# A change to a kernel

A Trainium2 kernel in raw Bass. Each change is traced through the code before it is run; then its result is given, and at the end why.

## The inputs

From the reference program:

~~~python
kernel_name = 'mk_gps_d1_gnn_r8_54e721'
~~~

The reference program's inputs, by name, type and shape:

~~~text
x: float32 [6250, 256]
src: int32 [100000]
dst: int32 [100000]
L0_gnn_Wq: float32 [256, 256]
L0_gnn_bq: float32 [256]
L0_gnn_Wk: float32 [256, 256]
L0_gnn_bk: float32 [256]
L0_gnn_Wv: float32 [256, 256]
L0_gnn_bv: float32 [256]
L0_gnn_Wskip: float32 [256, 256]
L0_gnn_bskip: float32 [256]
L0_gnn_ln1_g: float32 [256]
L0_gnn_ln1_b: float32 [256]
L0_gnn_W1: float32 [256, 1024]
L0_gnn_b1: float32 [1024]
L0_gnn_W2: float32 [1024, 256]
L0_gnn_b2: float32 [256]
L0_gnn_ln2_g: float32 [256]
L0_gnn_ln2_b: float32 [256]
L0_mix_Wqkv: float32 [256, 768]
L0_mix_Wout: float32 [256, 256]
L0_mix_gamma: float32 [256]
L0_ffn_router_w: float32 [8, 256]
L0_ffn_w1: float32 [8, 256, 256]
L0_ffn_b1: float32 [8, 256]
L0_ffn_w2: float32 [8, 256, 256]
L0_ffn_b2: float32 [8, 256]
~~~

## The kernel

This version passes the check below. Parts that the changes do not touch are left out, as marked.

~~~python
import concourse.bass as bass
from concourse import mybir
from contextlib import ExitStack
F32 = mybir.dt.float32
BF16 = mybir.dt.bfloat16
I32 = mybir.dt.int32
U32 = mybir.dt.uint32
ALU = mybir.AluOpType
ACT = mybir.ActivationFunctionType
AX = mybir.AxisListType.X
N, D = 6250, 256
E = 100000
P = 125
NT = N // P
EG = 2 * P
NG = E // EG
H, HD = 4, D // 4
# ... lines 18 to 22 left out
NGR = NT // 2
# ... lines 24 to 29 left out
SPC = 8
NCH = 57
NSTEP = NCH * SPC
T = 2 * SPC
R = H * T
VH = HD + 1
SLOT = H * VH
RING = 3
# ... lines 38 to 40 left out
def ds(start, size):
    return bass.ds(start, size)
def wait(eng, sem, value):
    if isinstance(value, int) and value <= 0:
        return
    eng.wait_ge(sem, value)
# ... lines 47 to 58 left out
def rsqrt_newton(dve, cnt, var, half, y, t):
    yi, ti = y.bitcast(I32), t.bitcast(I32)
    cnt.chain(dve.tensor_scalar(t, var, EPS, None, ALU.add))
    cnt.mark(dve.tensor_scalar(half, t, -0.5, None, ALU.mult))
    cnt.chain(dve.tensor_scalar(yi, ti, 1, None, ALU.arith_shift_right))
    cnt.chain(dve.tensor_scalar(yi, yi, -1, MAGIC, ALU.mult, ALU.add))
    for _ in range(3):
        cnt.chain(dve.tensor_tensor(t, y, y, ALU.mult))
        cnt.chain(dve.tensor_tensor(t, t, half, ALU.mult))
        cnt.chain(dve.scalar_tensor_tensor(y, t, 1.5, y, ALU.add, ALU.mult))
# ... lines 69 to 91 left out
class Consts:
    def __init__(self, ctx, nc):
# ... lines 94 to 99 left out
        self.slots = sb("slots", [P, NT + 1, SLOT])
        self.mixmat = sb("mixmat", [128, KC, D])
def node_phase(nc, c, x, w, kv_d, s1_d, qm_d):
    with ExitStack() as ctx:
# ... lines 104 to 113 left out
        kmix = sb("kmix", [P, NT, D])
        vmix = sb("vmix", [P, NT, KC, 129])
# ... lines 116 to 123 left out
        st = sb("st", [P, 6])
# ... lines 125 to 168 left out
        last_k = NT // 2 - 1
# ... lines 170 to 178 left out
        def _(sp):
# ... lines 180 to 184 left out
            def load(k, b):
                wait(sp, s_xn, 2 * k + b - 1 if not isinstance(k, int) or k else 0)
                sp.dma_start(xt[:, b, :], x[ds((2 * k + b) * P, P), :]).then_inc(s_x[b], 16)
            def store(k, b):
# ... lines 189 to 191 left out
                sp.dma_start(kv_d[ds(n * P, P), :], kv[:, b, :]).then_inc(s_kvo[b], 16)
                sp.dma_start(s1_d[ds(n * P, P), :], s1[:, b, :]).then_inc(s_s1o[b], 16)
                sp.wait_ge(s_qm, n + 1)
                sp.dma_start(qm_d[ds(n * P, P), :], qm[:, b, :]).then_inc(s_qmo[b], 16)
# ... lines 196 to 208 left out
            for s in (s_kvo, s_s1o, s_qmo):
                for b in range(2):
                    sp.wait_ge(s[b], 16 * (NT // 2))
        @block.vector
        def _(dve):
            def norm(k, b):
# ... lines 215 to 217 left out
                cnt.chain(dve.bn_stats(st[:, :], xt[:, b, :]))
                hold(dve, cell[:, :])
                cnt.chain(dve.bn_aggr(mv[:, :], st[:, :]))
# ... lines 221 to 228 left out
            def tile(k, b):
# ... lines 230 to 233 left out
                dve.tensor_tensor(c.slots[:, ds(n + 1, 1), 0:D].rearrange("p a d -> p (a d)"),
                                  pqk[0:P, 0:D], bias[:, 0, :], ALU.add)
                if again:
                    dve.wait_ge(s_kvo[b], 16 * k)
                dve.tensor_tensor(kv[:, b, 0:D], pqk[0:P, D:2 * D], bias[:, 1, :], ALU.add).then_inc(s_qk, 1)
                dve.wait_ge(s_g[1], n + 1)
                dve.tensor_tensor(kv[:, b, D:2 * D], pvs[0:P, 0:D], bias[:, 2, :], ALU.add)
# ... lines 241 to 243 left out
                dve.tensor_tensor(s1[:, b, :], pvs[0:P, D:2 * D], xnb[:, b, :], ALU.add).then_inc(s_vs, 1)
                if not (isinstance(k, int) and n == NT - 1):
# ... lines 246 to 260 left out
                cnt.chain(dve.tensor_reduce(hm[:, 1, :], e3, AX, ALU.add))
# ... lines 262 to 275 left out
            def shift(k, b):
                n = 2 * k + b
                wait(dve, s_cx, n - 1 if not isinstance(k, int) or k else 0)
                dve.tensor_tensor(ek[:, b, :], kmix[:, ds(n, 1), :].rearrange("p a d -> p (a d)"), mb[:, :],
                                  ALU.subtract).then_inc(s_ks, 1)
            tiles(dve, shift)
            dve.wait_ge(s_cx, NT)
# ... lines 283 to 292 left out
        def _(pool):
            pool.memset(vmix[:, :, :, 128:129], 1.0).then_inc(s_one, 1)
            pool.wait_ge(s_b, 64)
            def tile(k, b):
# ... lines 297 to 301 left out
                pool.tensor_tensor(xnb[:, b, :], xn[:, b, :], bias[:, 3, :], ALU.add).then_inc(s_xnb, 1)
# ... lines 303 to 310 left out
        def _(act):
            def tile(k, b):
# ... lines 313 to 316 left out
                act.activation(xnT[:, b, :, :], pT[:, 0:2 * P].rearrange("p (c n) -> p c n", c=KC),
                               ACT.Copy).then_inc(s_Tc, 1)
                act.wait_ge(s_eqr, n + 1)
                act.activation(eq[:, b, :], eq[:, b, :], ACT.Exp).then_inc(s_eq, 1)
                act.wait_ge(s_g[2], n + 1)
                act.activation(kmix[:, ds(n, 1), :].rearrange("p a d -> p (a d)"), pmqk[0:P, D:2 * D],
                               ACT.Copy).then_inc(s_km, 1)
                act.wait_ge(s_g[3], n + 1)
                act.activation(vmix[:, ds(n, 1), :, 0:128].rearrange("p a c d -> p (a c) d"),
                               pmv[0:P, 0:D].rearrange("p (c d) -> p c d", c=KC), ACT.Copy).then_inc(s_vm, 1)
            tiles(act, tile)
            def keyexp(k, b):
                act.wait_ge(s_ks, 2 * k + b + 1)
                act.activation(ek[:, b, :], ek[:, b, :], ACT.Exp).then_inc(s_ek, 1)
            tiles(act, keyexp)
        @block.tensor
        def _(pe):
            def turn(n, b):
                pe.wait_ge(s_xn, n + 1)
                wait(pe, s_Tc, n)
# ... lines 337 to 340 left out
            def project(n, b, g, out, weights, freed):
                for s in freed:
                    wait(pe, s, n)
# ... lines 344 to 346 left out
            def tile(k, b, turns=True):
# ... lines 348 to 350 left out
                project(n, b, 1, pvs[0:P, :], lambda cc: wg[:, cc, 2 * D:4 * D], [s_vs])
                if not (isinstance(k, int) and n == NT - 1):
                    turn(n + 1, 1 - b)
                project(n, b, 2, pmqk[0:P, :], lambda cc: wm[:, cc, 0:2 * D], [s_eqr, s_km])
                project(n, b, 3, pmv[0:P, 0:D], lambda cc: wm[:, cc, 2 * D:3 * D], [s_vm])
            pe.wait_ge(s_w, 16 * 6)
            turn(0, 0)
            tiles(pe, tile)
            pe.wait_ge(s_rm, NT)
            pe.wait_ge(s_Tc, NT)
            for cc in range(KC):
                t = pe.transpose(pT[:, cc * P:(cc + 1) * P], rmax[:, cc * 128:(cc + 1) * 128], c.ident[0:P, 0:P])
            t.then_inc(s_rT, 1)
            pe.wait_ge(s_mc, 1)
            pe.wait_ge(s_vm, NT)
            for cc in range(KC):
                t = pe.transpose(pmv[0:1, cc * 128:(cc + 1) * 128], mcol[:, cc:cc + 1], c.ident[:, :])
            t.then_inc(s_mrT, 1)
            pe.wait_ge(s_mr, 1)
            pe.wait_ge(s_vs, NT)
            pe.matmul(pvs[0:P, 0:D], c.ones[0:1, 0:P], mrow[:, :], start=True, stop=True).then_inc(s_mbT, 1)
            pe.wait_ge(s_one, 1)
            def context(k, b):
                n = 2 * k + b
                pe.wait_ge(s_ek, n + 1)
                for cc in range(KC):
                    m = pe.matmul(pcx[cc][:, 0:129], ek[:, b, cc * 128:(cc + 1) * 128],
                                  vmix[:, ds(n, 1), cc, :].rearrange("p a d -> p (a d)"),
                                  start=isinstance(k, int) and n == 0, stop=isinstance(k, int) and n == NT - 1)
                m.then_inc(s_cx, 1)
            tiles(pe, context)
            pe.wait_ge(s_cn, KC)
            for cc in range(KC):
                t = pe.transpose(pT[:, cc * 128:(cc + 1) * 128], cxn[:, cc, :], c.ident[:, :])
            t.then_inc(s_cT, 1)
            pe.wait_ge(s_cTc, 1)
            for cc in range(KC):
                m = pe.matmul(pqk[:, cc * D:(cc + 1) * D], cxT[:, cc, :], wo[:, cc, :], start=True, stop=True)
            m.then_inc(s_mm, 1)
class Chunk:
    def __init__(self, i, off):
        self.i, self.off = i, off
        self.c, self.ring, self.turn = RING * i + off, off % RING, i + off // RING
    def plus(self, k):
# ... lines 395 to 407 stand in the diff
        def sb(name, shape, dt=F32):
            return ctx.enter_context(nc.sbuf_tensor("e_" + name, shape, dt))
        self.src = sb("src", [P, 2 * NSTEP], I32)
        self.row = sb("row", [P, 2 * NSTEP])
        self.breaks = sb("breaks", [P, 2, 2 * NSTEP], BF16)
        self.mask = sb("mask", [P, 2 * NSTEP], BF16)
        self.keep = sb("keep", [P, NSTEP])
        self.tile = sb("tile", [1, NSTEP], I32)
def step_tables(nc, c, st, src, dst):
    with ExitStack() as ctx:
        def sb(name, shape, dt=F32):
            return ctx.enter_context(nc.sbuf_tensor("t_" + name, shape, dt))
        def sem(name):
            return ctx.enter_context(nc.semaphore("t_" + name))
        raw = sb("raw", [GP, 4, GC, EG], I32)
        val = sb("val", [GP, 4, GC, EG])
        thr = sb("thr", [GP, NT - 1])
        steps = sb("steps", [128, NSTEP])
        le = sb("le", [GP, GC, NT - 1])
        gid = sb("gid", [GP, GC])
        last = sb("last", [GP, GC])
        past = sb("past", [GP, GC, NSTEP])
        gq = sb("gq", [128, NSTEP])
        nq = sb("nq", [128, NSTEP])
        pick = sb("pick", [GP, GC, NSTEP])
        m2 = sb("m2", [P, 2, 2 * NSTEP])
        ps = [ctx.enter_context(nc.psum_tensor(f"t_ps{k}", [128, 512], F32)) for k in range(8)]
        s_set, s_in, s_io = sem("set"), sem("in"), sem("iota")
        s_v, s_past, s_cnt, s_pick, s_got = sem("link"), sem("past"), sem("cnt"), sem("pick"), sem("got")
        block = ctx.enter_context(nc.Block())
        @block.gpsimd
        def _(pool):
            pool.iota(gid[:, :], pattern=[[GP, GC]], base=0, channel_multiplier=1,
                      allow_small_or_imprecise_dtypes=True).then_inc(s_io, 1)
            pool.iota(steps[:, :], pattern=[[1, NSTEP]], base=0, channel_multiplier=0,
                      allow_small_or_imprecise_dtypes=True).then_inc(s_io, 1)
            pool.iota(thr[:, :], pattern=[[P, NT - 1]], base=P, channel_multiplier=0,
                      allow_small_or_imprecise_dtypes=True).then_inc(s_io, 1)
        @block.sync
        def _(sp):
            groups = dst.rearrange("(c g e) -> g c e", g=GP, e=EG)
            rows = dst.rearrange("(g e) -> g e", e=EG)
            sp.dma_start(raw[:, 0, :, :], groups).then_inc(s_in, 16)
# ... lines 451 to 461 left out
        def _(dve):
# ... lines 463 to 474 left out
            cnt.chain(dve.tensor_reduce(last[:, :], le[:, :, :], AX, ALU.add))
            cnt.chain(dve.tensor_tensor(last[:, :], last[:, :], gid[:, :], ALU.add))
# ... lines 477 to 488 left out
            for j in range(2):
                dve.tensor_copy(pair(st.src[:, :])[:, :, j], ps[2 + j][0:P, 0:NSTEP])
                cnt.mark(dve.scalar_tensor_tensor(pair(st.row[:, :])[:, :, j], nq[0:P, :], -float(P),
                                                  ps[j][0:P, 0:NSTEP], ALU.mult, ALU.add))
                for f in range(2):
                    dve.tensor_scalar(pair(st.breaks[:, f, :])[:, :, j], ps[4 + 2 * f + j][0:P, 0:NSTEP],
                                      NEG, None, ALU.mult)
            dve.wait_ge(s_v, cnt.at)
            cnt.mark(dve.tensor_scalar(m2[:, 0, :], st.row[:, :], 0.0, NEG, ALU.is_lt, ALU.mult))
            cnt.chain(dve.tensor_scalar(m2[:, 1, :], st.row[:, :], float(P - 1), NEG, ALU.is_gt, ALU.mult))
            dve.tensor_tensor(st.mask[:, :], m2[:, 0, :], m2[:, 1, :], ALU.add)
            cnt.chain(dve.tensor_scalar(nq[:, :], nq[:, :], float(NT - 1), None, ALU.min))
            dve.tensor_copy(st.tile[:, :], nq[0:1, :])
            dve.memset(st.keep[:, 0:1], 0.0)
            dve.tensor_tensor(st.keep[:, 1:NSTEP], nq[0:P, 1:NSTEP], nq[0:P, 0:NSTEP - 1], ALU.is_equal)
# ... lines 504 to 516 left out
def edge_phase(nc, c, st, kv_d):
    with ExitStack() as ctx:
# ... lines 519 to 524 left out
        kv = sb("kv", [P, RING, SPC, 2, 2 * D])
        idx = sb("idx", [P, RING, T], I32)
        oh = sb("oh", [P, RING, SPC, 2, P])
        ohT = sb("ohT", [P, 2, 2, P])
        prod = sb("prod", [P, 2, D])
        score = sb("score", [P, RING, H, T])
# ... lines 531 to 537 left out
        seg = sb("seg", [R, P])
        ex = sb("ex", [P, RING, H, T])
        row = sb("rows", [1, 6, H, T + 1])
        before = sb("before", [1, 2, H, T])
        fix = sb("fix", [1, 3, H])
        scale = sb("scale", [P, H])
# ... lines 544 to 555 left out
        exT = pX[0:P, 0:R]
        cinT = [pS[0:R, 500 + k:501 + k] for k in range(2)]
        growT = pX[0:P, 136:136 + H]
        RF0, RF1, RFO, RB0, RB1, RBO = range(6)
        s_gath = [[sem(f"rows_in{r}_{s}") for s in range(SPC)] for r in range(RING)]
        names = ("idx_staged", "gather_go", "onehot", "onehotT_psum", "onehotT", "query_rows", "prod", "scored",
                 "masked", "marks", "scoreT", "marksT", "fwd_own", "ends", "fwd_rows", "fwd_carry", "bwd_own",
                 "starts", "bwd_rows", "bwd_carry", "segmax", "shifted", "exped", "maxrow", "exT", "ex",
                 "fixarg", "fixexp", "fixrow", "fixcol", "scale", "rescaled", "weighted", "summed", "added", "link", "turn_go")
        S = {n: sem(n) for n in names}
        block = ctx.enter_context(nc.Block())
        @block.gpsimd
        def _(pool):
            def gather(k):
                for s in range(SPC):
                    free = (k.c - RING) * SPC + s + 1
                    if s == 0:
                        wait(pool, S["weighted"], free)
                        pool.tensor_copy(idx[:, k.ring, :], st.src[:, ds(k.c * T, T)]).then_inc(S["idx_staged"], 1)
                        pool.wait_ge(S["idx_staged"], k.c + 1)
                    else:
                        wait(pool, S["weighted"], free)
                    pool.sem_inc(S["gather_go"], 1)
                    for j in range(2):
                        pool.indirect_dma_start(
                            out=kv[:, k.ring, s, j, :], out_offset=None, in_=kv_d[:, :],
                            in_offset=bass.IndirectOffsetOnAxis(ap=idx[:, k.ring, 2 * s + j:2 * s + j + 1], axis=0)
                        ).then_inc(s_gath[k.ring][s], 16)
            for k in range(RING):
                gather(Chunk(0, k))
            with pool.Fori(1, NCH // RING) as i:
                for u in range(RING):
                    gather(Chunk(i, u))
        @block.vector
        def _(dve):
            cnt = Count(dve, S["link"])
            for a in (RF0, RF1, RB0, RB1):
                cnt.mark(dve.memset(row[:, a, :, :], NEG))
            dve.wait_ge(S["link"], cnt.at)
            def onehot(k, s):
                wait(dve, S["summed"], (k.c - RING) * SPC + s + 1)
                for j in range(2):
                    m = dve.tensor_scalar(oh[:, k.ring, s, j, :], c.iota[0:P, 0:P],
                                          st.row[:, ds((k.c * SPC + s) * 2 + j, 1)], None, ALU.is_equal)
                m.then_inc(S["onehot"], 1)
            def score_step(k, s):
                q = k.c * SPC + s
                dve.wait_ge(S["query_rows"], q + 1)
                dve.wait_ge(s_gath[k.ring][s], 32 * k.turn + 32)
                dve.tensor_tensor(prod[:, :, :], pq[s % 2][0:P, :].rearrange("p (j d) -> p j d", j=2),
                                  kv[:, k.ring, s, :, 0:D], ALU.mult).then_inc(S["prod"], 1)
                dve.wait_ge(S["prod"], q + 1)
                dve.tensor_reduce(score[:, k.ring, :, 2 * s:2 * s + 2].rearrange("p h j -> p j h"),
                                  prod[:, :, :].rearrange("p j (h d) -> p j h d", h=H), AX, ALU.add
                                  ).then_inc(S["scored"], 1)
            def add_step(k, s, n):
                q = k.c * SPC + s
                wait(dve, S["added"], q)
                slot = c.slots[:, ds(n, 1), :].rearrange("p a v -> p (a v)")
                if s == 0 and k.within(1, NCH):
                    dve.wait_ge(S["scale"], k.c)
                    dve.tensor_tensor(slot.rearrange("p (h v) -> p h v", h=H), slot.rearrange("p (h v) -> p h v", h=H),
                                      scale[:, :].unsqueeze(2).broadcast_to([P, H, VH]),
                                      ALU.mult).then_inc(S["rescaled"], 1)
                    dve.wait_ge(S["rescaled"], k.c)
                dve.wait_ge(S["summed"], q + 1)
                dve.scalar_tensor_tensor(slot, slot, st.keep[:, ds(q, 1)], pa[s % 2][0:P, 0:SLOT],
                                         ALU.mult, ALU.add).then_inc(S["added"], 1)
            def softmax_stage(k, s):
                if s == 0:
                    dve.wait_ge(S["scored"], (k.c + 1) * SPC)
                    wait(dve, S["scoreT"], k.c)
                    dve.tensor_tensor(masked[:, :, :], score[:, k.ring, :, :],
                                      st.mask[:, ds(k.c * T, T)].unsqueeze(1).broadcast_to([P, H, T]),
                                      ALU.add).then_inc(S["masked"], 1)
                if s == 2:
                    dve.wait_ge(S["marksT"], k.c + 1)
                    dve.tensor_tensor_scan(fwd[:, :], marksT[:, 0, :], scoreT, NEG, ALU.add, ALU.max
                                           ).then_inc(S["fwd_own"], 1)
                if s == 3:
                    dve.wait_ge(S["ends"], k.c + 1)
                    if k.within(1, NCH):
                        dve.wait_ge(S["fwd_rows"], 3 * k.c)
                        dve.tensor_copy(row[:, RF1, :, 0], row[:, RFO, :, T])
                    dve.tensor_copy(row[:, RF1, :, 1:T + 1], rows3[:, 0, :, :])
                    dve.tensor_copy(row[:, RB0, :, 0:T], rows3[:, 2, :, :])
                    dve.tensor_copy(row[:, RF0, :, 1:T + 1], rows3[:, 1, :, :]).then_inc(S["fwd_rows"], 1)
                    dve.wait_ge(S["fwd_rows"], 3 * k.c + 1)
                    dve.tensor_tensor_scan(flat(RFO), flat(RF0), flat(RF1), NEG, ALU.add, ALU.max
                                           ).then_inc(S["fwd_rows"], 1)
                    dve.wait_ge(S["fwd_rows"], 3 * k.c + 2)
                    dve.tensor_copy(before[:, 0, :, :], row[:, RFO, :, 0:T]).then_inc(S["fwd_rows"], 1)
                if s == 4:
                    dve.wait_ge(S["fwd_carry"], k.c + 1)
                    dve.tensor_copy(carry_in[:, 0:1], cinT[0]).then_inc(S["segmax"], 1)
                    dve.wait_ge(S["segmax"], 4 * k.c + 1)
                    dve.tensor_tensor_scan(fwd[:, :], marksT[:, 0, :], scoreT, carry_in[:, 0:1], ALU.add, ALU.max
                                           ).then_inc(S["segmax"], 1)
                    dve.wait_ge(S["segmax"], 4 * k.c + 2)
                    dve.tensor_tensor_scan(bwd[:, ::-1], marksT[:, 1, ::-1], fwd[:, ::-1], NEG, ALU.add, ALU.max
                                           ).then_inc(S["bwd_own"], 1)
                if s == 5:
                    dve.wait_ge(S["starts"], k.c + 1)
                    dve.tensor_copy(row[:, RB1, :, 0:T], rowb).then_inc(S["bwd_rows"], 1)
                    dve.wait_ge(S["bwd_rows"], 3 * k.c + 1)
                    dve.tensor_tensor_scan(flat(RBO)[:, ::-1], flat(RB0)[:, ::-1], flat(RB1)[:, ::-1], NEG,
                                           ALU.add, ALU.max).then_inc(S["bwd_rows"], 1)
                    dve.wait_ge(S["bwd_rows"], 3 * k.c + 2)
                    dve.tensor_copy(before[:, 1, :, :], row[:, RBO, :, 1:T + 1]).then_inc(S["bwd_rows"], 1)
                if s == 6:
                    dve.wait_ge(S["bwd_carry"], k.c + 1)
                    dve.tensor_copy(carry_in[:, 1:2], cinT[1]).then_inc(S["segmax"], 1)
                    dve.wait_ge(S["segmax"], 4 * k.c + 3)
                    dve.tensor_tensor_scan(bwd[:, ::-1], marksT[:, 1, ::-1], fwd[:, ::-1], carry_in[:, 1:2],
                                           ALU.add, ALU.max).then_inc(S["segmax"], 1)
                    dve.wait_ge(S["segmax"], 4 * k.c + 4)
                    wait(dve, S["exT"], k.c)
                    dve.tensor_tensor(seg[:, :], scoreT, bwd[:, :], ALU.subtract).then_inc(S["shifted"], 1)
                if s == 7:
                    dve.wait_ge(S["maxrow"], k.c + 1)
                    wait(dve, S["fixexp"], k.c)
                    dve.tensor_tensor(fix[:, 0, :], row[:, RF1, :, 0], rowm[:, :, 0],
                                      ALU.subtract).then_inc(S["link"], 1)
                    dve.wait_ge(S["link"], k.c + 5)
                    dve.scalar_tensor_tensor(fix[:, 1, :], marks[0:1, 0, :, 0], 0.0, fix[:, 0, :],
                                             ALU.is_equal, ALU.mult).then_inc(S["fixarg"], 1)
            def flat(a):
                return row[:, a, :, :].rearrange("p h t -> p (h t)")
            def rescale_row(k):
                dve.wait_ge(S["fixexp"], k.c + 1)
                dve.tensor_scalar(fix[:, 2, :], fix[:, 2, :], -1.0, None, ALU.add).then_inc(S["fixrow"], 1)
            def rescale_col(k):
                dve.wait_ge(S["fixcol"], k.c)
                dve.tensor_scalar(scale[:, :], growT, 1.0, None, ALU.add).then_inc(S["scale"], 1)
# ... lines 690 to 712 stand in the diff
            def weight(k, s):
                q = k.c * SPC + s
                act.wait_ge(S["ex"], k.c + 1)
                wait(act, S["summed"], q - 1)
                w4 = wv[:, s % 2, :, :].rearrange("p j (h v) -> p j h v", h=H)
                for j in range(2):
                    for h in range(H):
                        act.activation(w4[:, j, h, 0:HD], kv[:, k.ring, s, j, D + h * HD:D + (h + 1) * HD],
                                       ACT.Copy, scale=ex[:, k.ring, h, 2 * s + j:2 * s + j + 1])
                act.activation(w4[:, :, :, HD], ex[:, k.ring, :, 2 * s:2 * s + 2].rearrange("p h j -> p j h"),
                               ACT.Copy).then_inc(S["weighted"], 1)
            def keep_onehotT(k, s):
                q = k.c * SPC + s
                act.wait_ge(S["onehotT_psum"], q + 1)
                wait(act, S["query_rows"], q - 1)
                act.activation(ohT[:, s % 2, :, :], ptv[s % 2], ACT.Copy).then_inc(S["onehotT"], 1)
            def softmax_stage(k, s):
                if s == 0:
                    wait(act, S["fixarg"], k.c)
                    wait(act, S["scoreT"], k.c)
                    act.activation(marks[:, :, :, :],
                                   st.breaks[:, :, ds(k.c * T, T)].unsqueeze(2).broadcast_to([P, 2, H, T]),
                                   ACT.Copy).then_inc(S["marks"], 1)
                if s == 1:
                    act.wait_ge(S["scoreT"], k.c + 1)
                    wait(act, S["shifted"], k.c)
                    for f in range(2):
# ... lines 740 to 763 stand in the diff
            chunk_bodies(act, body)
        @block.tensor
        def _(pe):
            def turn_onehot(k, s):
                q = k.c * SPC + s
                pe.wait_ge(S["onehot"], q + 1)
                wait(pe, S["onehotT"], q - 1)
                for j in range(2):
                    m = pe.transpose(ptv[s % 2][:, j, :], oh[:, k.ring, s, j, :], c.ident[0:P, 0:P])
                m.then_inc(S["onehotT_psum"], 1)
            def query_rows(k, s, n):
                q = k.c * SPC + s
                pe.wait_ge(S["onehotT"], q + 1)
                wait(pe, S["prod"], q - 1)
                for j in range(2):
                    m = pe.matmul(pq[s % 2][0:P, j * D:(j + 1) * D], ohT[:, s % 2, j, :],
                                  c.slots[:, ds(n + 1, 1), 0:D].rearrange("p a d -> p (a d)"), start=True, stop=True)
                m.then_inc(S["query_rows"], 1)
            def sum_step(k, s):
                q = k.c * SPC + s
                pe.wait_ge(S["weighted"], q + 1)
                wait(pe, S["added"], q - 1)
                for j in range(2):
                    m = pe.matmul(pa[s % 2][0:P, 0:SLOT], oh[:, k.ring, s, j, :], wv[:, s % 2, j, :],
                                  start=j == 0, stop=j == 1)
# ... lines 789 to 795 stand in the diff
                    wait(pe, S["marksT"], k.c)
                    pe.sem_inc(S["turn_go"], 1)
                    pe.transpose(scoreT, masked[:, :, :].rearrange("p h t -> p (h t)"), c.ident[0:P, 0:P])
                    for f in range(2):
# ... lines 800 to 854 stand in the diff
        self.i, self.b, self.turn = 2 * k + off, off % 2, k + off // 2
    def minus(self, n):
        g = Group(0, 0)
        g.i, g.b, g.turn = self.i - n, (self.b - n) % 2, None
        return g
    def within(self, low, high):
        return not isinstance(self.i, int) or low <= self.i < high
def group_bodies(eng, body):
    for g in range(3):
        body(Group(0, g))
    with eng.Fori(1, (NGR - 3) // 2) as k:
        body(Group(k, 1))
        body(Group(k, 2))
    for g in range(NGR - 2, NGR + 1):
        body(Group((NGR - 3) // 2, g - (NGR - 3)))
def dense_phase(nc, c, w, s1_d, qm_d, out):
    with ExitStack() as ctx:
        def sb(name, shape, dt=F32):
            return ctx.enter_context(nc.sbuf_tensor("d_" + name, shape, dt))
        def ps(name):
            return ctx.enter_context(nc.psum_tensor("d_" + name, [128, 512], F32))
        def sem(name):
            return ctx.enter_context(nc.semaphore("d_" + name))
        W1, W2 = sb("W1", [128, KC, FF]), sb("W2", [128, NF, D])
        We1, We2 = sb("We1", [128, NE, KC, D]), sb("We2", [128, NE, KC, D])
        bf1, be1 = sb("bf1", [128, NF]), sb("be1", [128, NE, KC])
        be2 = sb("be2", [NE, D])
        wr, wrT = sb("wr", [NE, D]), sb("wrT", [128, KC, NE])
        rows = sb("rows", [P, 6, D])
        LG1, LB1, FB2, LG2, LB2, GAM = range(6)
        s1, qm, xt = (sb(n, [P, 2, 2, D]) for n in ("s1", "qm", "xt"))
        r, h, hb, mix, tok = (sb(n, [P, 2, D]) for n in ("r", "h", "hb", "mix", "tok"))
        acc = sb("acc", [P, 2, 2, D])
        qT, hT = (sb(n, [128, KC, 2 * P]) for n in ("qT", "hT"))
        tokT = sb("tokT", [128, 2, KC, 2 * P])
        fT = sb("fT", [128, NF, 2 * P])
        eT = sb("eT", [128, 2, KC, 2 * P])
        den = sb("den", [P, 2, 2, H])
        st, mv, nw = sb("st", [P, 2, 6]), sb("mv", [P, 2, 2]), sb("nw", [P, 3, 2])
        pr = sb("pr", [P, 2, NE])
        pm = sb("pm", [P, 4, 2])
        top = sb("top", [P, 2, 8])
        topi = sb("topi", [P, 2, 8], U32)
        topf = sb("topf", [P, 2, 2])
# ... lines 899 to 904 left out
        py = [ps(f"py{b}") for b in range(2)]
# ... lines 906 to 913 left out
        S = {n: sem(n) for n in names}
# ... lines 915 to 922 left out
        def _(sp):
            def load(g):
                two = slice(None)
                for dst, src, s, used, count in ((s1, s1_d, s_s1, "h", g.i - 1), (qm, qm_d, s_qm, "qT_psum", g.i - 1),
                                                 (xt, w["x"], s_x, "mixx", 2 * (g.i - 1))):
                    wait(sp, S[used], count)
                    sp.dma_start(dst[:, g.b, :, :],
                                 src[ds(g.i * (2 * P), 2 * P), :].rearrange("(t p) d -> p t d", p=P)).then_inc(s[g.b], 16)
            def store(g):
                sp.wait_ge(S["acc"], (g.i + 1) * ACC_STEPS)
                sp.dma_start(out[ds(g.i * (2 * P), 2 * P), :].rearrange("(t p) d -> p t d", p=P),
# ... lines 934 to 950 left out
            def body(g):
                if g.within(1, NGR - 1):
                    load(Group2(g))
                if g.within(1, NGR + 1):
# ... lines 955 to 963 left out
        def _(pool):
            pool.wait_ge(s_c, 16 * NSMALL)
            def body(g):
                if not g.within(0, NGR):
                    return
                pool.wait_ge(S["h"], g.i + 1)
                wait(pool, S["r2"], g.i)
                pool.tensor_tensor(hb[:, :, :], h[:, :, :], bcast(FB2), ALU.add).then_inc(S["hb"], 1)
# ... lines 972 to 975 left out
                pool.tensor_tensor(mix[:, :, :], mix[:, :, :], xt[:, g.b, :, :], ALU.add).then_inc(S["mixx"], 1)
            group_bodies(pool, body)
        @block.vector
        def _(dve):
            def norm(cnt, src, dst, last, sem_last):
                for t in range(2):
                    at = cnt.mark(dve.bn_stats(st[:, t, :], src[:, t, :]))
                dve.wait_ge(S["link"], at)
                for t in range(2):
                    if t == 0:
                        hold(dve, cell[:, :])
                    cnt.mark(dve.bn_aggr(mv[:, t, :], st[:, t, :]))
# ... lines 988 to 997 left out
            def hidden_state(g, cnt):
                slot = c.slots[:, ds(2 * g.i, 2), :].rearrange("p t (h v) -> p t h v", h=H)
                cnt.chain(dve.tensor_scalar(den[:, 0, :, :], slot[:, :, :, HD], 1e-16, None, ALU.add))
                cnt.chain(dve.reciprocal(den[:, 1, :, :], den[:, 0, :, :]))
                r4 = r[:, :, :].rearrange("p t (h v) -> p t h v", h=H)
                for t in range(2):
                    cnt.mark(dve.tensor_tensor(r4[:, t], slot[:, t, :, 0:HD],
                                               den[:, 1, t, :].unsqueeze(2).broadcast_to([P, H, HD]), ALU.mult))
                dve.wait_ge(S["link"], cnt.at)
                dve.wait_ge(s_s1[g.b], 16 * g.turn + 16)
                cnt.chain(dve.tensor_tensor(r[:, :, :], r[:, :, :], s1[:, g.b, :, :], ALU.add))
# ... lines 1009 to 1016 left out
                dve.tensor_tensor(h[:, :, :], h[:, :, :], bcast(LB1), ALU.add).then_inc(S["h"], 1)
# ... lines 1018 to 1020 left out
            def tokens(g, cnt):
                dve.wait_ge(S["ffn"], g.i + 1)
                dve.wait_ge(S["hb"], g.i + 1)
                dve.tensor_tensor(r[:, :, :], pair(pw), hb[:, :, :], ALU.add).then_inc(S["r2"], 1)
# ... lines 1025 to 1029 left out
                cnt.chain(dve.tensor_tensor(r[:, :, :], r[:, :, :], bcast(LB2), ALU.add))
                dve.wait_ge(S["mixx"], 2 * g.i + 2)
                cnt.chain(dve.tensor_tensor(r[:, :, :], r[:, :, :], mix[:, :, :], ALU.add))
                norm(cnt, r, tok, None, S["tok"])
                dve.wait_ge(S["tok"], g.i + 1)
                if g.within(2, NGR):
                    dve.wait_ge(s_out[g.b], 16 * g.turn)
                dve.tensor_tensor(acc[:, g.b, :, :], r[:, :, :], tok[:, :, :], ALU.add).then_inc(S["accinit"], 1)
            def route(g, cnt):
# ... lines 1039 to 1044 left out
                cnt.chain(dve.tensor_reduce(pm[:, 1, :], pr[:, :, :], AX, ALU.add))
# ... lines 1046 to 1057 left out
                cnt.chain(dve.tensor_tensor(pm[:, 3, :], top[:, :, 0], top[:, :, 1], ALU.add))
# ... lines 1059 to 1067 left out
                dve.tensor_tensor(comb[:, g.b, :, :], hit[:, 0, :, :], hit[:, 1, :, :], ALU.add).then_inc(S["comb"], 1)
            def accumulate(m, e):
# ... lines 1070 to 1072 left out
                if e == NE:
                    dve.wait_ge(S["acc"], m.i * ACC_STEPS + e)
                    dve.tensor_tensor(acc[:, m.b, :, :], acc[:, m.b, :, :], p, ALU.add).then_inc(S["acc"], 1)
# ... lines 1076 to 1081 left out
                for t in range(2):
                    last = dve.scalar_tensor_tensor(acc[:, m.b, t, :], p[:, t, :], comb[:, m.b, t, e:e + 1],
                                                    acc[:, m.b, t, :], ALU.mult, ALU.add)
                last.then_inc(S["acc"], 1)
            def body(g):
                cnt = Count(dve, S["link"], g.i * BODY_LINKS)
                here, before = g.within(0, NGR), g.within(1, NGR + 1)
# ... lines 1089 to 1109 left out
        def _(act):
            act.wait_ge(s_c, 16 * NSMALL)
            def body(g):
                here, before = g.within(0, NGR), g.within(1, NGR + 1)
                m = g.minus(1)
                hid = Count(act, S["gelu"], hidden_base(g))
                def turned(src, dst, psum, made):
                    act.wait_ge(S[psum], g.i + 1)
                    act.activation(dst, src[:, 0:4 * P].rearrange("p (c n) -> p c n", c=KC), ACT.Copy).then_inc(S[made], 1)
# ... lines 1119 to 1123 left out
                def expert(e):
                    y = m.i * (NE + 1) + e
                    wait(act, S["y"], y - 1)
# ... lines 1127 to 1133 left out
                if here:
                    turned(pT[1], hT[:, :, :], "hT_psum", "hT")
                    wait(act, S["ffn"], g.i)
                    for f in range(NF):
                        gelu(fT[:, f, :], bf1[:, f:f + 1])
                if before:
                    act.wait_ge(S["combT_psum"], m.i + 1)
                    wait(act, S["y"], m.i * (NE + 1))
                    act.activation(combT[:, :], pl[0:NE, 2 * P:4 * P], ACT.Copy).then_inc(S["combT"], 1)
                    for e in range(2, NE):
                        expert(e)
                if here:
                    turned(pT[0], tokT[:, g.b, :, :], "tokT_psum", "tokT")
                    act.wait_ge(S["logit_shift"], g.i + 1)
                    act.activation(pr[:, :, :], pr[:, :, :], ACT.Exp).then_inc(S["logit_exp"], 1)
            group_bodies(act, body)
        @block.tensor
        def _(pe):
# ... lines 1152 to 1157 left out
            def body(g):
                here, before = g.within(0, NGR), g.within(1, NGR + 1)
# ... lines 1160 to 1168 left out
                def hidden(weights, acts):
                    wait(pe, S["gelu"], hid.at - 1)
# ... lines 1171 to 1178 left out
                def expert_down(e, gelus):
                    y = m.i * (NE + 1) + e
                    wait(pe, S["acc"], y - 1)
# ... lines 1182 to 1187 left out
                if here:
                    pe.wait_ge(s_qm[g.b], 16 * g.turn + 16)
                    wait(pe, S["tokT"], g.i)
# ... lines 1191 to 1201 left out
                if here:
                    pe.wait_ge(S["qT"], g.i + 1)
                    wait(pe, S["r2"], g.i)
# ... lines 1205 to 1211 left out
                if here:
                    pe.wait_ge(S["h"], g.i + 1)
                    wait(pe, S["hT"], g.i)
# ... lines 1215 to 1225 left out
                if before:
# ... lines 1227 to 1233 left out
                    wait(pe, S["acc"], m.i * (NE + 1) + NE - 1)
# ... lines 1235 to 1252 left out
def build(nc, w, out):
# ... lines 1254 to 1256 left out
    with ExitStack() as ctx:
# ... lines 1258 to 1260 left out
        with ExitStack() as ectx:
            st = Steps(ectx, nc)
            step_tables(nc, c, st, w["src"], w["dst"])
            edge_phase(nc, c, st, kv_d)
# ... lines 1265 to 1280 left out
~~~

## The check

Each version is built for the chip and then run in the instruction-level simulator with its race detector on. The run must end, and the outputs must be finite and agree with the reference within bounds. A version can fail by a data race, a semaphore race, a deadlock, NaN or inf, wrong values, a read of memory that it has not written, or a refusal by the build. The simulator fills memory that was never written with NaN and refuses most reads of bytes that still belong to an earlier tile.

## Change 1, to the kernel above

~~~diff
--- before.py
+++ after.py
@@ -395,13 +395,16 @@
         return Chunk(self.i, self.off + k)
     def within(self, low, high):
         return not isinstance(self.c, int) or low <= self.c < high
+    def step(self, s):
+        k = self.plus(s // SPC)
+        return (k, s % SPC) if k.within(0, NCH) else None
 def chunk_bodies(eng, body):
     for c in range(-1, RING):
         body(Chunk(0, c))
     with eng.Fori(1, NCH // RING - 1) as i:
         for u in range(RING):
             body(Chunk(i, u))
-    for c in range(NCH - RING, NCH + 1):
+    for c in range(NCH - RING, NCH + 2):
         body(Chunk(NCH // RING - 1, c - (NCH - RING)))
 class Steps:
     def __init__(self, ctx, nc):
@@ -690,23 +693,23 @@
             def body(k):
                 nxt, prv = k.plus(1), k.plus(-1)
                 for s in range(SPC):
-                    adds = prv.within(0, NCH)
-                    if adds:
-                        n = dve.value_load(st.tile[0:1, ds(prv.c * SPC + s, 1)], min_val=0, max_val=NT - 1)
-                    if adds and s == 0 and prv.within(1, NCH):
+                    add = prv.step(s - 3)
+                    if add:
+                        n = dve.value_load(st.tile[0:1, ds(add[0].c * SPC + add[1], 1)], min_val=0, max_val=NT - 1)
+                    if s == 1 and prv.within(1, NCH):
                         rescale_row(prv)
-                    after = nxt if s + 1 < SPC else nxt.plus(1)
-                    if after.within(0, NCH):
-                        onehot(after, (s + 1) % SPC)
+                    if nxt.step(s - 1):
+                        score_step(*nxt.step(s - 1))
+                    if nxt.step(s + 3):
+                        onehot(*nxt.step(s + 3))
+                    if add:
+                        add_step(*add, n)
+                    if s == 2 and prv.within(1, NCH):
+                        rescale_col(prv)
                     if k.within(0, NCH):
                         softmax_stage(k, s)
-                    if nxt.within(0, NCH):
-                        score_step(nxt, s)
-                    if adds and s == 0 and prv.within(1, NCH):
-                        rescale_col(prv)
-                    if adds:
-                        add_step(prv, s, n)
-            onehot(Chunk(0, 0), 0)
+            for s in range(3):
+                onehot(Chunk(0, 0), s)
             chunk_bodies(dve, body)
         @block.scalar
         def _(act):
@@ -740,24 +743,27 @@
                         m = act.activation(marksT[:, f, :], marksP[:, f, :], ACT.Copy,
                                            accum_out=mark_sum[:, f:f + 1])
                     m.then_inc(S["marksT"], 1)
-                if s == 6:
-                    act.wait_ge(S["shifted"], k.c + 1)
-                    act.activation(seg[:, :], seg[:, :], ACT.Exp, scale=HD ** -0.5).then_inc(S["exped"], 1)
-                if s == 7:
-                    act.wait_ge(S["exT"], k.c + 1)
-                    act.activation(ex[:, k.ring, :, :].rearrange("p h t -> p (h t)"), exT, ACT.Copy
-                                   ).then_inc(S["ex"], 1)
-                    act.wait_ge(S["fixarg"], k.c + 1)
-                    wait(act, S["fixcol"], k.c - 1)
-                    act.activation(fix[:, 2, :], fix[:, 1, :], ACT.Exp, scale=HD ** -0.5).then_inc(S["fixexp"], 1)
+            def softmax_exp(k):
+                act.wait_ge(S["shifted"], k.c + 1)
+                act.activation(seg[:, :], seg[:, :], ACT.Exp, scale=HD ** -0.5).then_inc(S["exped"], 1)
+            def softmax_kept(k):
+                act.wait_ge(S["exT"], k.c + 1)
+                act.activation(ex[:, k.ring, :, :].rearrange("p h t -> p (h t)"), exT, ACT.Copy
+                               ).then_inc(S["ex"], 1)
+                act.wait_ge(S["fixarg"], k.c + 1)
+                wait(act, S["fixcol"], k.c - 1)
+                act.activation(fix[:, 2, :], fix[:, 1, :], ACT.Exp, scale=HD ** -0.5).then_inc(S["fixexp"], 1)
             def body(k):
                 nxt, prv = k.plus(1), k.plus(-1)
                 for s in range(SPC):
-                    after = nxt if s + 1 < SPC else nxt.plus(1)
-                    if after.within(0, NCH):
-                        keep_onehotT(after, (s + 1) % SPC)
-                    if prv.within(0, NCH):
-                        weight(prv, s)
+                    if s == SPC - 1 and k.within(0, NCH):
+                        softmax_exp(k)
+                    if nxt.step(s + 1):
+                        keep_onehotT(*nxt.step(s + 1))
+                    if prv.step(s - 1):
+                        weight(*prv.step(s - 1))
+                    if s == 0 and prv.within(0, NCH):
+                        softmax_kept(prv)
                     if k.within(0, NCH):
                         softmax_stage(k, s)
             keep_onehotT(Chunk(0, 0), 0)
@@ -789,7 +795,7 @@
                 m.then_inc(S["summed"], 1)
             idR = c.ident[0:R, 0:R]
             def softmax_stage(k, s):
-                if s == 0:
+                if s == 1:
                     pe.wait_ge(S["masked"], k.c + 1)
                     pe.wait_ge(S["marks"], k.c + 1)
                     wait(pe, S["shifted"], k.c)
@@ -800,55 +806,57 @@
                         m = pe.transpose(marksP[:, f, :], marks[:, f, :, :].rearrange("p h t -> p (h t)"),
                                          c.ident[0:P, 0:P])
                     m.then_inc(S["scoreT"], 1)
-                if s == 2:
+                if s == 3:
                     pe.wait_ge(S["fwd_own"], k.c + 1)
                     pe.wait_ge(S["marksT"], k.c + 1)
                     pe.sem_inc(S["turn_go"], 1)
                     for a, col in enumerate((fwd[:, P - 1:P], mark_sum[:, 0:1], mark_sum[:, 1:2])):
                         m = pe.transpose(pR[:, a * R:(a + 1) * R], col, idR)
                     m.then_inc(S["ends"], 1)
-                if s == 3:
+                if s == 4:
                     pe.wait_ge(S["fwd_rows"], 3 * k.c + 3)
                     pe.sem_inc(S["turn_go"], 1)
                     pe.transpose(cinT[0], before[:, 0, :, :].rearrange("p h t -> p (h t)"), c.ident[0:1, 0:1]).then_inc(S["fwd_carry"], 1)
-                if s == 4:
+                if s == 5:
                     pe.wait_ge(S["bwd_own"], k.c + 1)
                     pe.sem_inc(S["turn_go"], 1)
                     pe.transpose(pR[:, 3 * R:4 * R], bwd[:, 0:1], idR).then_inc(S["starts"], 1)
-                if s == 5:
+                if s == 6:
                     pe.wait_ge(S["bwd_rows"], 3 * k.c + 3)
                     pe.sem_inc(S["turn_go"], 1)
                     pe.transpose(cinT[1], before[:, 1, :, :].rearrange("p h t -> p (h t)"), c.ident[0:1, 0:1]).then_inc(S["bwd_carry"], 1)
-                if s == 6:
+                if s == 7:
                     pe.wait_ge(S["shifted"], k.c + 1)
                     wait(pe, S["fixarg"], k.c)
                     pe.sem_inc(S["turn_go"], 1)
                     pe.transpose(pR[:, 4 * R:5 * R], bwd[:, 0:1], idR).then_inc(S["maxrow"], 1)
-                if s == 7:
-                    pe.wait_ge(S["exped"], k.c + 1)
-                    wait(pe, S["ex"], k.c)
-                    pe.sem_inc(S["turn_go"], 1)
-                    pe.transpose(exT, seg[:, :], idR).then_inc(S["exT"], 1)
+            def exp_back(k):
+                pe.wait_ge(S["exped"], k.c + 1)
+                wait(pe, S["ex"], k.c)
+                pe.sem_inc(S["turn_go"], 1)
+                pe.transpose(exT, seg[:, :], idR).then_inc(S["exT"], 1)
             def body(k):
                 nxt, prv = k.plus(1), k.plus(-1)
                 for s in range(SPC):
                     if nxt.within(0, NCH):
                         n = pe.value_load(st.tile[0:1, ds(nxt.c * SPC + s, 1)], min_val=0, max_val=NT - 1)
-                    if s == 0 and prv.within(1, NCH):
+                    if s == 0 and prv.within(0, NCH):
+                        exp_back(prv)
+                    if s == 2 and prv.within(1, NCH):
                         pe.wait_ge(S["fixrow"], prv.c)
                         wait(pe, S["scale"], prv.c - 1)
                         pe.matmul(growT, oh[0:1, prv.ring, 0, 0, :], fix[:, 2, :], start=True, stop=True
                                   ).then_inc(S["fixcol"], 1)
-                    after = nxt if s + 1 < SPC else nxt.plus(1)
-                    if after.within(0, NCH):
-                        turn_onehot(after, (s + 1) % SPC)
+                    if k.within(0, NCH):
+                        softmax_stage(k, s)
+                    if nxt.step(s + 2):
+                        turn_onehot(*nxt.step(s + 2))
                     if nxt.within(0, NCH):
                         query_rows(nxt, s, n)
-                    if prv.within(0, NCH):
-                        sum_step(prv, s)
-                    if k.within(0, NCH):
-                        softmax_stage(k, s)
-            turn_onehot(Chunk(0, 0), 0)
+                    if prv.step(s - 2):
+                        sum_step(*prv.step(s - 2))
+            for s in range(2):
+                turn_onehot(Chunk(0, 0), s)
             chunk_bodies(pe, body)
 class Group:
     def __init__(self, k, off):
~~~

### Trace

1. The hunks, in order.
   - `Chunk.step` is new: it maps a step offset to a (chunk, step) pair, or None. `chunk_bodies` gains one last body, c = 58.
   - Vector body: `add_step` moves to `prv.step(s - 3)`, `score_step` to `nxt.step(s - 1)`, `onehot` to `nxt.step(s + 3)`, `rescale_row` to s = 1, `rescale_col` to s = 2. Three one-hots come first. Touched: `oh`, `prod`, `score`, `pq`, `pa`, `scale`, `c.slots`.
   - Scalar body: `softmax_exp` runs at the head of s = 7, `softmax_kept(prv)` at s = 0 of the next body, and `weight` at `prv.step(s - 1)`. Touched: `seg`, `ex`, `fix`, `wv`, `exT`.
   - Tensor body: softmax stages come one s later, `exp_back(prv)` at s = 0, growT at s = 2, `turn_onehot` at `nxt.step(s + 2)`, `sum_step` at `prv.step(s - 2)`. Two turns come first. Touched: `pX`, `pS`, `pR`, `ptv`, `ohT`.

2. Index arithmetic. Static bodies are c = -1..2, the loop has i = 1..17 so c = 3..53, and the tail is 54..58. Python gives `-3 // 8 = -1` and `-3 % 8 = 5`, so `prv.step(-3)` is chunk k-2, step 5. In the loop at u = 0 that is off = -2: c = 3i-2, ring 1, and (3i-2) mod 3 = 1. `score_step` at s = 0 uses off 0, whose turn is i. Dynamic chunks span at lowest 1 (body 3) and at highest 55 (body 53), so treating `within` as true is right in all of them.

3. Is every step run exactly once?
   - Onehot: prefix (0,0..2), then body -1 gives (0,3) to (1,2), and body 0 starts at (1,3).
   - Turns: prefix (0,0),(0,1), then body -1 s = 0 gives (0,2). Keeps: (0,0), then (0,1).
   - Scores: body -1 gives (0,0..6), and body 0 s = 0 gives (0,7).
   - Tail: body 57 does weights (56,0..6), sums (56,0..5), adds (56,0..4). Body 58 does weight (56,7), sums (56,6..7), adds (56,5..7). `exp_back`, `softmax_kept` and rescaling of 56 fall in body 57.

   The sequences are contiguous, so the absolute counts q + 1 still match.

4. Does masking precede the last score? Vector body 0, s = 0 runs `score_step` of (0,7) before `softmax_stage(k, s)`, whose `wait_ge(S["scored"], (k.c + 1) * SPC)` needs 8. The eighth increment stands ahead of it in the queue.

5. Can the engines deadlock? Ranks by body k and step s.
   - Tensor at s needs: onehot `nxt.step(s+2)` (vector s-1), onehotT `nxt.step(s)` (scalar s-1), prod two back (vector s-1), weighted `prv.step(s-2)` (scalar s-1), added two back (vector s-1). Its softmax stages need vector s-1 and scalar marks and marksT from s-1 or earlier. `exp_back` needs exped from scalar s = 7 of the former body; growT needs fixrow from vector s = 1.
   - Scalar at s needs: onehotT_psum `nxt.step(s+1)` (tensor s-1), query_rows two back (tensor s-1), summed two back (tensor s-1). At s = 0 it needs exT from tensor s = 0, at s = 1 scoreT from tensor s = 1, and `softmax_exp` needs shifted from vector s = 6.
   - Vector at s needs: query_rows `nxt.step(s-1)` and summed `prv.step(s-3)` (tensor s-1), then ends, fwd_carry, starts, bwd_carry, maxrow from tensor at s = 3, 4, 5, 6, 7, plus fixexp from scalar s = 0 at s = 1 and fixcol from tensor s = 2 at s = 2.

   Every tensor wait looks back to s-1, so same-s waits of the other two close. No cycle among these three.

6. Does the deeper one-hot prefetch hit the ring? At body k, s = 5, `onehot` of (k+2, 0) waits for summed ≥ (k-1)*8 + 1. That is `sum_step` (k-1, 0), on tensor at s = 2. At k = 10, q = 72 gives the 73rd increment; the wait is 9*8+1 = 73. The growT matmul reads `oh[0:1, prv.ring, 0, 0, :]` at s = 2 ahead of that same sum, and the Trainium skill (TensorE page) states matmuls complete in program order. Overwriting waits for the later one.

7. Gathers: pool waits for `weighted` of (c-3, s). Score of (k+1, s-1) in body k needs weights of (k-2, s-1), issued by scalar in body k-1 at s. This is earlier, so neither starved nor overwritten. `ex` ring: `softmax_kept` at s = 0 writes ring c after `weight` of (c-1, 7), which uses another ring; (c, 0) follows at s = 1 behind `wait_ge(S["ex"], k.c + 1)`.

8. Rescaling. Does the rescale land before the right add? Scale for chunk c is made in body c+1, s = 2; adds (c-1, 7) run at that s, before it, and (c, 0) runs at s = 3 behind `wait_ge(S["scale"], k.c)`. So all adds of c-1 precede the multiplication, as the algebra needs. `fix[:, 2, :]` is rewritten by chunk c's Exp only after fixcol ≥ c-1, which is the growT read of c-1.

9. `c.slots`: query_rows reads slot n+1, adds write slot n. Could an add overwrite a query still needed? Step q writes slot m, the query of tile m-1, and queries of all steps up to q precede it through prod, scored, ex, weighted and summed. Later steps read slot m+1 or above, given the non-decreasing tiles the keep test assumes. More lag on adds is harmless.

10. PSUM. `pq`: `wait(pe, S["prod"], q - 1)`. `pa`: added q-1. `ptv`: onehotT q-1. Each covers the parity reuse. In `pX`, exT of chunk c is read by scalar before fixexp; growT of c waits for fixrow, which waits for fixexp, so the scalar read is over. The vector growT read at s = 2 precedes shifted of c+1, which precedes exped and the next exT write. In `pS`, the stage waits are kept: masked, marks, shifted, marksT. The bank of `pR` lies in omitted lines. rowm's read is not ordered ahead of the exT write by a semaphore; the printed lines do not show a shared bank.

11. Same-engine links: prod RAW waits for prod, scans of this engine's own results wait for segmax, fwd_rows or bwd_rows, fix waits for `link` k.c + 5 (four memsets plus one per chunk). `seg` is rewritten only behind `wait(dve, S["exT"], k.c)`, and `exp_back(c-1)` supplies that at s = 0. `marks` waits for fixarg and scoreT. No new operand kind or tensor is introduced.

12. Weighing: no race, lost step or cycle appears in the printed lines. The riskiest access is the one-hot written up to two chunks ahead over a slot that growT also reads; `wait(dve, S["summed"], (k.c - RING) * SPC + s + 1)` closes it. A residual doubt is the undisclosed bank of `pR`. The forecast is a pass.

Verdict before the run: it passes the check (chance of passing: 86 in 100).

### Result

The version failed with a data race.

~~~text
RaceCondition: Single-core race (core 0)
WRITE(e_prod) without proper synchronization with prior op READ(e_prod) which is DVE instruction #1420, but this WRITE is only synchronized with DVE instructions through #1419.
Prior Instruction I-1692 : DVE TensorReduce wait:S[e_prod]>=1 out=[dt.float32@e_score_set:[[192, 125], [1, 2], [16, 4]]] in=[dt.float32@e_prod_set:[[512, 125], [64, 8], [1, 64]]] op=AluOpType.add axis=AxisListType.X  update:S[e_scored]++1
Current Instruction I-1697 : DVE TensorTensor wait:S[e_rows_in0_1]>=32 out=[dt.float32@e_prod_set:[[512, 125], [1, 512]]] in=[dt.float32@e_pq1_set:[[512, 125], [1, 512]], dt.float32@e_kv_set+1024:[[24576, 125], [512, 2], [1, 256]]] op=AluOpType.mult  update:S[e_prod]++1
~~~

## Trying a fix

The message says the TensorTensor I-1697, `score_step` (0,1), writes `prod` while the TensorReduce I-1692 of (0,0), DVE #1420, is not known to have read it. Knowledge ends at #1419, the multiply of (0,0), through `S["prod"]`. Formerly `turn_onehot` (0,2) preceded `query_rows` (0,1) on tensor, and waited for onehot 3, issued after that reduction; the query wait carried this back. Now `turn_onehot(*nxt.step(s + 2))` waits for onehot 4 there, but `onehot(*nxt.step(s + 3))` issues it at s = 0, before `score_step(*nxt.step(s - 1))` at s = 1. The deeper prefetch removed the order. With `prod` a single buffer, a repair must order every multiply after the preceding reduction. Waiting for `scored` at q supplies exactly that and keeps the schedule; a second buffer would take more edits. No other printed buffer relies on this lost path.

~~~diff
--- before.py
+++ after.py
@@ -606,4 +606,5 @@
                 dve.wait_ge(S["query_rows"], q + 1)
                 dve.wait_ge(s_gath[k.ring][s], 32 * k.turn + 32)
+                wait(dve, S["scored"], q)
                 dve.tensor_tensor(prod[:, :, :], pq[s % 2][0:P, :].rearrange("p (j d) -> p j d", j=2),
                                   kv[:, k.ring, s, :, 0:D], ALU.mult).then_inc(S["prod"], 1)
~~~

Before the multiply of step q, exactly q reductions stand earlier in the vector queue, so the wait can always be met; q = 0 is skipped by `wait`. Increment q + 1 comes behind the wait, so the count is safe. No memory or semaphore is added, and the dynamic count resembles the existing waits. The risk left is a second lost ordering, possibly in the `pR` bank or another left-out line; the printed waits cover the other reuses. Chance of passing: 88 in 100.

The patched version passed the check.

The run confirms that making each multiply wait for `scored` at q removes the reported race, and the check reports no second fault in the patched version; that version was not run on a chip. The patch cures the fault with one wait for the reduction just before. It gives up only the freedom of a multiply to start before that reduction ends, and every part of the change stays.

## Why change 1 failed

The deciding rule comes from the message: on the Vector engine, queue order alone does not order one compute instruction's write after an earlier one's read. `prod` is a single buffer, so each multiply needs a path of waits back to the last reduction or to a vector compute instruction behind it. Before the change that path ran by way of the one-hots and `query_rows`.

The failing version was not run on a chip, so harm there is not shown. The Trainium skill calls the Vector queue strict FIFO (TensorE page) and gives a measured stale same-engine read-after-write, removed by one intervening op (VectorE page). The reported pair is a write-after-read with two one-hot ops between, so that measurement is not of this case.

The trace in hindsight. Step 11 stopped short. Its "prod RAW waits for prod" is true, but it covers only the multiply-to-reduce edge; the step never asked what orders the next multiply after the reduce. Step 10 made the parity check for `pq`, `pa` and `ptv`, but `prod[:, :, :]` has no parity index at all, so reuse comes at every step.

The printed code showed it. Ahead of its multiply, `score_step` waits only for `query_rows` and `s_gath`, and neither of these follows the previous reduce by itself.

Step 5 listed the dependencies that lead back to the one-hots but used them only to look for a cycle; the lead of one-hots over scores also decided which vector work they vouched for. Step 12's "no race" fell with step 11. Its doubt about the bank of `pR` is not what the message reports, and the patched version leaves it as it was.

To carry over. When a change issues a producer further ahead of a step on the same engine, list the buffers of that step that are written again later, single or in a ring, and recheck the write-after-read edge of each: trace the waits before the overwrite back to the last read itself or, where that is a compute instruction, to a later compute instruction or drain on its engine, since a round trip through other engines may have supplied the order.
